# A change to a kernel

A Trainium2 kernel in Tile. Each change is traced through the code before it is run; then its result is given, and at the end why.

## The inputs

From the reference program:

~~~python
kernel_name = 'mk_seq_postln_d1_jaxref_r4_7253f3'
~~~

The reference program's inputs, by name, type and shape:

~~~text
L0_attn_x: float32 [8, 1024, 256]
L0_attn_Wq: float32 [256, 256]
L0_attn_bq: float32 [256]
L0_attn_Wk: float32 [256, 256]
L0_attn_bk: float32 [256]
L0_attn_Wv: float32 [256, 256]
L0_attn_bv: float32 [256]
L0_attn_Wo: float32 [256, 256]
L0_attn_bo: float32 [256]
L0_attn_ln_g: float32 [256]
L0_attn_ln_b: float32 [256]
L0_ffn_ln1_g: float32 [256]
L0_ffn_ln1_b: float32 [256]
L0_ffn_w1: float32 [1024, 256]
L0_ffn_b1: float32 [1024]
L0_ffn_ln2_g: float32 [1024]
L0_ffn_ln2_b: float32 [1024]
L0_ffn_w2: float32 [256, 1024]
L0_ffn_b2: float32 [256]
~~~

## The kernel

This version passes the check below. Parts that the changes do not touch are left out, as marked.

~~~python
from contextlib import ExitStack
import concourse.bass as bass
import concourse.tile as tile
from concourse import mybir
from concourse.masks import make_identity
from concourse._compat import with_exitstack
F32 = mybir.dt.float32
I32 = mybir.dt.int32
F32R = mybir.dt.float32r
AF = mybir.ActivationFunctionType
ALU = mybir.AluOpType
AX = mybir.AxisListType
P = 128
EPS = 1e-5
ROUND = 12582912.0
RSQRT_SEED = float(0x5F3759DF)
@with_exitstack
def attn_ffn_postln_kernel(
    ctx: ExitStack,
    tc: tile.TileContext,
    x: bass.AP,
    wqkv: bass.AP,
    wo: bass.AP,
    w1: bass.AP,
    w2: bass.AP,
    rows: bass.AP,
    cols: bass.AP,
    out: bass.AP,
):
    nc = tc.nc
    B, N, C = x.shape
    HID = w1.shape[1]
    D = 16
    H = C // D
    KC = C // P
    HC = HID // P
    NT = N // P
    G = 4
    NB = NT // G
    TB = G * P
    const = ctx.enter_context(tc.tile_pool(name="const", bufs=1))
    xpool = ctx.enter_context(tc.tile_pool(name="xpool", bufs=1))
    small = ctx.enter_context(tc.tile_pool(name="small", bufs=4))
    big = ctx.enter_context(tc.tile_pool(name="big", bufs=1))
    ps = ctx.enter_context(tc.tile_pool(name="ps", bufs=2, space=bass.MemoryType.PSUM))
# ... lines 46 to 61 stand in the diff
    nc.sync.dma_start(xs[0][:, G:NT, :], x0[:, G:NT, :])
    nc.scalar.dma_start(cols_sb, cols)
    nc.scalar.dma_start(wo_sb, wo.rearrange("(k p) o -> p k o", p=P))
    nc.scalar.dma_start(wqkv_sb[:, :, 2 * C :], w3[:, :, 2 * C :])
    nc.gpsimd.dma_start(
# ... lines 67 to 72 stand in the diff
    ln_g, ln_b = cols_sb[:, 0:2], cols_sb[:, 2:4]
    ln1_g, ln1_b = cols_sb[:, 4:6], cols_sb[:, 6:8]
    ln2_g, ln2_b = cols_sb[:, 8:16], cols_sb[:, 16:24]
    ident = const.tile([P, P], F32, name="ident")
# ... lines 77 to 82 stand in the diff
    nc.gpsimd.affine_select(
        out=mask3, in_=mask3, compare_op=ALU.is_ge, fill=0.0, base=0,
        pattern=[[-D, P // D], [0, D]], channel_multiplier=1,
    )
    nc.gpsimd.affine_select(
        out=mask3, in_=mask3, compare_op=ALU.is_ge, fill=0.0, base=D - 1,
        pattern=[[D, P // D], [0, D]], channel_multiplier=-1,
    )
    def finish_all(steps):
        while True:
            try:
                next(steps)
            except StopIteration as end:
                return end.value
    def rsqrt(v, name):
        n = v.shape[1]
        y = small.tile([P, 2 * NT], F32, tag="ny", name=f"ny_{name}")[:, :n]
        t = small.tile([P, 2 * NT], F32, tag="nt", name=f"nt_{name}")[:, :n]
        yi = y.bitcast(I32)
        nc.vector.tensor_scalar(yi, v.bitcast(I32), 1, None, ALU.logical_shift_right)
        yield
        nc.vector.tensor_scalar(yi, yi, -1.0, RSQRT_SEED, ALU.mult, ALU.add)
        for step in range(3):
            yield
            nc.vector.tensor_tensor(t, y, y, ALU.mult)
            yield
            nc.vector.scalar_tensor_tensor(t, t, -0.5, v, ALU.mult, ALU.mult)
            yield
            nc.vector.scalar_tensor_tensor(y, t, 1.5, y, ALU.add, ALU.mult)
# ... lines 112 to 132 stand in the diff
                yield last
# ... lines 134 to 143 stand in the diff
        nc.vector.tensor_reduce(one, part[:, : n // o], AX.X, ALU.add)
        yield
        total = ps.tile([P, TB], F32, tag="tp", bufs=2, name=f"total_{name}")
        nc.tensor.matmul(total[:, 0:1], ones, one, start=True, stop=True)
        mean = small.tile([P, 1], F32, tag="mean", name=f"mean_{name}")
        nc.vector.tensor_scalar(mean, total[:, 0:1], 1.0 / (P * n), 1e-5, ALU.mult, ALU.max)
# ... lines 150 to 225 stand in the diff
            nc.vector.tensor_scalar(
                wo_c[:, k, :], wo_sb[:, k, :], ln_g[:, k : k + 1], None, ALU.mult
            )
            nc.tensor.matmul(
                pm[:, 0:C], ones, wo_c[:, k, :], start=(k == 0), stop=(k == KC - 1)
            )
        for k in range(KC):
            nc.vector.scalar_tensor_tensor(
                wo_c[:, k, :], pm[:, 0:C], -1.0 / C, wo_c[:, k, :], ALU.mult, ALU.add
            )
    order = ctx.enter_context(tc.manual_schedule())
    blocks = [(b, g) for b in range(B) for g in range(NB)]
    xT, q, qT, ekT, ek, pa = {}, {}, {}, {}, {}, {}
    mb, z, mx, a0, aT, sT, sm = {}, {}, {}, {}, {}, {}, {}
    ys, mvo = {}, {}
    def x_of(i):
        b, g = blocks[i]
        return xs[b][:, g * G : (g + 1) * G, :]
    def turned(dst, src, k, name):
        pt = ps.tile([P, TB], F32, tag="tp", bufs=2, name=name)
        for t in range(G):
            nc.tensor.transpose(pt[:, t * P : (t + 1) * P], src[:, t, k * P : (k + 1) * P], ident)
        nc.scalar.copy(dst, pt)
    def turn_x(i, k):
        if i >= len(blocks):
            return
        if k == 0:
            xT[i] = big.tile([P, KC, TB], F32, tag="xT", bufs=2, name=f"xT_{i}")
        turned(xT[i][:, k, :], x_of(i), k, f"ptx_{i}_{k}")
    def keys(i, c):
        b, g = blocks[i]
        if g == 0 and c == 0:
            mb[b] = small.tile([P, NB, KC], F32, tag="mb", name=f"mb_{b}")
            z[b] = small.tile([P, NB, KC], F32, tag="z", name=f"z_{b}")
        if c == 0:
            mx[i] = small.tile([P, KC], F32, tag="mx", name=f"mx_{i}")
            ekT[i] = []
        pk = ps.tile([P, TB], F32, tag="w", bufs=4, name=f"pk_{i}_{c}")
        for k in range(KC):
            nc.tensor.matmul(
                pk, wqkv_sb[:, k, C + c * P : C + (c + 1) * P], xT[i][:, k, :],
                start=(k == 0), stop=(k == KC - 1),
            )
        nc.vector.tensor_reduce(mx[i][:, c : c + 1], pk, AX.X, ALU.max)
        ekT[i].append(pk)
    def keys_exp(i):
        b, g = blocks[i]
        nb = small.tile([P, KC], F32, tag="nb", name=f"nb_{i}")
        nc.vector.tensor_tensor(mb[b][:, g, :], mx[i], bkv[:, 0:KC], ALU.add)
        more(1)
        nc.vector.tensor_tensor(nb, bkv[:, 0:KC], mb[b][:, g, :], ALU.subtract)
        dst = big.tile([P, KC, TB], F32, tag="ekT", name=f"ekT_{i}")
        for c in range(KC):
            nc.scalar.activation(
                dst[:, c, :], ekT[i][c], AF.Exp, bias=nb[:, c : c + 1],
                accum_out=z[b][:, g, c : c + 1],
            )
        ekT[i] = dst
    def turn_keys(i, t):
        if t == 0:
            ek[i] = big.tile([P, G, C], F32, tag="ek", name=f"ek_{i}")
        pt = ps.tile([P, TB], F32, tag="tp", bufs=2, name=f"pte_{i}_{t}")
        for n in range(2):
            for c in range(KC):
                nc.tensor.transpose(
                    pt[:, (n * KC + c) * P : (n * KC + c + 1) * P],
                    ekT[i][:, c, (t + n) * P : (t + n + 1) * P], ident,
                )
        nc.scalar.copy(ek[i][:, t : t + 2, :].rearrange("p t c -> p (t c)"), pt)
    def queries(i, t):
        if t == 0:
            q[i] = big.tile([P, G, C], F32, tag="q", bufs=2, name=f"q_{i}")
        pq = ps.tile([P, 2, C], F32, tag="w", bufs=4, name=f"pq_{i}_{t}")
        for n in range(2):
            for k in range(KC):
                nc.tensor.matmul(
                    pq[:, n, :], xT[i][:, k, (t + n) * P : (t + n + 1) * P],
                    wqkv_sb[:, k, 0:C], start=(k == 0), stop=(k == KC - 1),
                )
        nc.vector.tensor_tensor(
            q[i][:, t : t + 2, :], pq, bq_b.unsqueeze(1).to_broadcast([P, 2, C]), ALU.add
# ... lines 307 to 309 left out
    def queries_max(i):
        qm = small.tile([P, G * H], F32, tag="qm", bufs=2, name=f"qm_{i}")
        nc.vector.tensor_reduce(qm, heads(i), AX.X, ALU.max)
        nc.gpsimd.tensor_tensor(
            heads(i), heads(i), qm.unsqueeze(2).to_broadcast([P, G * H, D]), ALU.subtract
# ... lines 315 to 317 left out
    def queries_sum(i):
        rq = small.tile([P, G * H], F32, tag="rq", bufs=2, name=f"rq_{i}")
        nc.vector.tensor_reduce(rq, heads(i), AX.X, ALU.add)
        more(1)
        nc.vector.reciprocal(rq, rq)
        nc.gpsimd.tensor_tensor(
            heads(i), heads(i), rq.unsqueeze(2).to_broadcast([P, G * H, D]), ALU.mult
        )
    def turn_queries(i, k):
        if not 0 <= i < len(blocks):
            return
        if k == 0:
            qT[i] = big.tile([P, KC, TB], F32, tag="qT", bufs=3, name=f"qT_{i}")
        turned(qT[i][:, k, :], q[i], k, f"ptq_{i}_{k}")
    def keys_x(i, c):
        if c == 0:
            pa[i] = ps.tile([P, KC, C], F32, tag="w", bufs=4, name=f"pa_{i}")
        for t in range(G):
            nc.tensor.matmul(
                pa[i][:, c, :], ek[i][:, t, c * P : (c + 1) * P], x_of(i)[:, t, :],
                start=(t == 0), stop=(t == G - 1),
            )
    def blocks_sum(b):
        m = small.tile([P, KC], F32, tag="m", name=f"m_{b}")
        nc.vector.tensor_tensor(m, mb[b][:, 0, :], mb[b][:, 1, :], ALU.max)
        e = small.tile([P, NB, KC], F32, tag="e", name=f"e_{b}")
        more(1)
        nc.vector.tensor_tensor(
            e, mb[b], m.unsqueeze(1).to_broadcast([P, NB, KC]), ALU.subtract
        )
        nc.scalar.activation(e, e, AF.Exp)
        return e, m
    def blocks_weights(b, e, m):
        nc.vector.tensor_tensor(z[b], z[b], e, ALU.mult)
        more(1)
        nc.vector.tensor_tensor(m, z[b][:, 0, :], z[b][:, 1, :], ALU.add)
        more(1)
        nc.vector.reciprocal(m, m)
        more(1)
        nc.vector.tensor_tensor(e, e, m.unsqueeze(1).to_broadcast([P, NB, KC]), ALU.mult)
    def first_block(b, e):
        for c in range(KC):
            nc.scalar.activation(
                a0[b][:, c, :], a0[b][:, c, :], AF.Copy, scale=e[:, 0, c : c + 1]
            )
    def second_block(b, e):
        for c in range(KC):
            nc.vector.scalar_tensor_tensor(
                a0[b][:, c, :], pa[2 * b + 1][:, c, :], e[:, 1, c : c + 1], a0[b][:, c, :],
                ALU.mult, ALU.add,
            )
    def state_turn(b):
        pt = ps.tile([P, TB], F32, tag="tp", bufs=2, name=f"pta_{b}")
        for k in range(KC):
            for c in range(KC):
                nc.tensor.transpose(
                    pt[:, (k * KC + c) * P : (k * KC + c + 1) * P],
                    a0[b][:, c, k * P : (k + 1) * P], ident,
                )
        aT[b] = big.tile([P, KC, C], F32, tag="aT", name=f"aT_{b}")
        nc.scalar.copy(aT[b].rearrange("p k c -> p (k c)"), pt)
    def state_values(b):
        pst = ps.tile([P, TB], F32, tag="tp", bufs=2, name=f"pst_{b}")
        sT[b] = big.tile([P, KC, P], F32, tag="sT", name=f"sT_{b}")
        for c in range(KC):
            for k in range(KC):
                nc.tensor.matmul(
                    pst[:, c * P : (c + 1) * P],
                    wqkv_sb[:, k, 2 * C + c * P : 2 * C + (c + 1) * P],
                    aT[b][:, k, c * P : (c + 1) * P], start=(k == 0), stop=(k == KC - 1),
                )
        for c in range(KC):
            nc.vector.scalar_tensor_tensor(
                sT[b][:, c, :], pst[:, c * P : (c + 1) * P], bkv[:, KC + c : KC + c + 1],
                mask, ALU.add, ALU.mult,
            )
    def state_out(b, c):
        if c == 0:
            sm[b] = big.tile([P, KC, P + C], F32, tag="sm", name=f"sm_{b}")
        pm = ps.tile([P, TB], F32, tag="tp", bufs=2, name=f"psm_{b}_{c}")
        s0, m0 = (0, P) if c == 0 else (C, 0)
        nc.tensor.transpose(pm[:, s0 : s0 + P], sT[b][:, c, :], ident)
        nc.tensor.matmul(
            pm[:, m0 : m0 + C], sT[b][:, c, :], wo_c[:, c, :], start=True, stop=True
        )
        nc.scalar.copy(sm[b][:, c, :], pm[:, 0 : P + C])
    def attend(i, t):
        if not 0 <= i < len(blocks):
            return
        b, g = blocks[i]
# ... lines 408 to 414 stand in the diff
                po[:, c * P : c * P + P + C], qT[i][:, c, t * P : (t + 1) * P],
                sm[b][:, c, :], start=(c == 0), stop=(c == KC - 1), skip_group_check=True,
            )
        o = big.tile([P, KC, P], F32, tag="o", bufs=4, name=f"o_{i}_{t}")
        nc.scalar.copy(o, po.rearrange("p (i c) -> p i c", c=P)[:, 0:4:3, :])
        nc.scalar.copy(ys[i][:, t, :], po[:, P : P + C])
        st = small.tile([P, 6], F32, tag="sto", name=f"sto_{i}_{t}")
        def rest():
            nc.vector.bn_stats(st, o.rearrange("p i c -> p (i c)"))
            yield
            nc.vector.bn_aggr(mvo[b][:, g * G + t, :], st)
        soon.append(rest())
    def norm(b, tiles):
        xb, n = xs[b], len(tiles)
        lo, hi = tiles[0], tiles[-1] + 1
        v = small.tile([P, 2 * NT], F32, tag="nv", name=f"nvo_{b}_{lo}")[:, :n]
        nc.vector.tensor_scalar(v, mvo[b][:, lo:hi, 1], EPS, None, ALU.add)
        yield
        rs = yield from rsqrt(v, f"o_{b}_{lo}")
        yield
        mv = small.tile([P, NT, 2], F32, tag="mvy", name=f"mvy_{b}_{lo}")[:, :n, :]
        late = []
        for t in tiles:
            nc.vector.scalar_tensor_tensor(
                xb[:, t, :], ys[2 * b + t // G][:, t % G, :], rs[:, t - lo : t - lo + 1],
                xb[:, t, :], ALU.mult, ALU.add,
            )
            yield
            st = small.tile([P, 6], F32, tag="st", name=f"st_y_{b}_{t}")
            nc.vector.bn_stats(st, xb[:, t, :])
            yield
            nc.vector.bn_aggr(mv[:, t - lo, :], st)
            yield
        v = small.tile([P, 2 * NT], F32, tag="nv", name=f"nvy_{b}_{lo}")[:, : 2 * n]
        nc.vector.tensor_scalar(v[:, :n], mv[:, :, 1], EPS, None, ALU.add)
        yield
        nc.vector.tensor_scalar(v[:, n:], mv[:, :, 1], 1.0 + EPS, EPS * EPS, ALU.mult, ALU.add)
        yield
        rs = yield from rsqrt(v, f"y_{b}_{lo}")
        yield
        sh = small.tile([P, NT], F32, tag="shy", name=f"shy_{b}_{lo}")[:, :n]
        nc.vector.scalar_tensor_tensor(sh, mv[:, :, 0], -1.0, rs[:, :n], ALU.mult, ALU.mult)
        rs2 = rs2_all[:, b * NT + lo : b * NT + hi]
        yield
        nc.vector.tensor_tensor(rs2, rs[:, n:], rs[:, :n], ALU.mult)
        yield
        nc.vector.tensor_tensor(rs2, rs2, v[:, :n], ALU.mult)
        for t in tiles:
# ... lines 463 to 474 stand in the diff
        rs2 = rs2_all[:, b * NT + g * G : b * NT + (g + 1) * G]
        nc.gpsimd.tensor_tensor(
            h0[i], x_of(i), rs2.unsqueeze(2).to_broadcast([P, G, C]), ALU.mult
        )
        nc.gpsimd.dma_start(
            x_of(i), bout.unsqueeze(1).to_broadcast([P, G, C]), accum_op=ALU.add
# ... lines 481 to 557 stand in the diff
                x_t, x_t, rs[:, t : t + 1], sh[:, t : t + 1], ALU.mult, ALU.add
            )
# ... lines 560 to 636 stand in the diff
                while queue and next(queue[0], soon) is soon:
                    queue.pop(0)
                if queue:
                    break
    def apply(n):
        for _ in range(n):
            if applies:
                x_t, sh, rs = applies.pop(0)
                nc.scalar.activation(x_t, x_t, AF.Identity, bias=sh, scale=rs)
    def slot():
        if ffn:
            next(slots, None)
    turn_x(0, 0)
    turn_x(0, 1)
    for i in range(len(blocks) + NB):
        real, ffn = i < len(blocks), i >= len(blocks)
        b, g = i // NB, i % NB
        first = g == 0 and b > 0
        if first:
            second_block(b - 1, e)
        if real:
            keys(i, 0)
        turn_x(i + 1, 0)
        apply(1)
        if first:
            state_turn(b - 1)
        slot()
        if real:
            keys(i, 1)
            keys_exp(i)
        if first:
            state_values(b - 1)
        slot()
        more(4)
        if real:
            queries(i, 0)
        next(prep, None)
        more(4)
        turn_x(i + 1, 1)
        if g == 1 and real:
            e, m = blocks_sum(b)
        if first:
            state_out(b - 1, 0)
            slot()
            state_out(b - 1, 1)
        else:
            attend(i - NB, 0)
        more(4)
        slot()
        if real:
            queries(i, 2)
            more(1)
            queries_max(i)
        if first:
            attend(i - NB, 0)
        more(4)
        if real:
            turn_keys(i, 0)
        if g == 1 and real:
            blocks_weights(b, e, m)
        attend(i - NB, 1)
        next(prep, None)
        more(6)
        slot()
        if real:
            turn_keys(i, 2)
        turn_queries(i - 1, 0)
        attend(i - NB, 2)
        apply(1)
        more(6)
        slot()
        if real:
            queries_exp(i)
            keys_x(i, 0)
        next(prep, None)
        more(6)
        turn_queries(i - 1, 1)
        apply(1)
        if real:
            queries_sum(i)
# ... lines 717 to 719 left out
        if real:
            keys_x(i, 1)
            if g == 0:
                a0[b] = big.tile([P, KC, C], F32, tag="a0", bufs=2, name=f"a0_{b}")
                nc.scalar.copy(a0[b], pa[i])
            nc.gpsimd.dma_start(
                x_of(i), crow.unsqueeze(1).to_broadcast([P, G, C]), accum_op=ALU.add
# ... lines 727 to 730 left out
        if i > 0:
            next(prep, None)
        if b == B:
            later.append(norm(B - 1, range(g * G, (g + 1) * G)))
        elif g == 1 and b > 0:
            later.append(norm(b - 1, range(NT)))
        if i == len(blocks) - 2:
            for _ in prep:
                pass
            next(slots)
    for _ in slots:
        more(8)
        apply(2)
    while soon or later or applies:
        more(1)
        apply(1)
_OUT_SHAPE = (8, 1024, 256)
def kernel(**inputs):
# ... lines 749 to 751 left out
    from concourse import mybir as _mybir
    from concourse.bass_utils import run_bass_kernel_spmd as _run
    a = {name: _np.asarray(v) for name, v in inputs.items()}
    at = {name[len("L0_attn_"):]: v for name, v in a.items() if name.startswith("L0_attn_")}
    ff = {name[len("L0_ffn_"):]: v for name, v in a.items() if name.startswith("L0_ffn_")}
    laid = {
# ... lines 758 to 762 left out
        "rows": _np.concatenate([at["bq"], at["bk"], at["bv"], at["bo"], ff["b2"], ff["b1"]]),
        "cols": _np.concatenate(
            [at["ln_g"], at["ln_b"], ff["ln1_g"], ff["ln1_b"], ff["ln2_g"], ff["ln2_b"]]
# ... lines 766 to 769 left out
    for name, v in laid.items():
        v = _np.ascontiguousarray(v)
        arrays[f"in_{name}_dram"] = v
        args.append(nc.dram_tensor(f"in_{name}_dram", v.shape, _mybir.dt.from_np(v.dtype), kind="ExternalInput").ap())
    args.append(nc.dram_tensor("out_0_dram", _OUT_SHAPE, _mybir.dt.float32, kind="ExternalOutput").ap())
# ... lines 775 to 778 left out
~~~

## The check

Each version is built for the chip and then run in the instruction-level simulator with its race detector on. The run must end, and the outputs must be finite and agree with the reference within bounds. A version can fail by a data race, a semaphore race, a deadlock, NaN or inf, wrong values, a read of memory that it has not written, or a refusal by the build. The simulator fills memory that was never written with NaN and refuses most reads of bytes that still belong to an earlier tile. Tile gives a tile its slot at its first write; tiles of one tag take their slots in the order in which the code first writes them, while other ready work may be reordered; a deadlock over slots is found when the kernel is built.

## Change 1, to the kernel above

~~~diff
--- before.py
+++ after.py
@@ -46,16 +46,17 @@
     wqkv_sb = const.tile([P, KC, 3 * C], F32, name="wqkv_sb")
     wo_sb = const.tile([P, KC, C], F32, name="wo_sb")
     t1 = const.tile([P, KC, HID], F32R, name="t1")
-    t2 = const.tile([P, HC, C], F32R, name="t2")
+    t2 = const.tile([P, HC, C + 2], F32R, name="t2")
     rows_sb = const.tile([P, 3, C], F32, name="rows_sb")
     cols_sb = const.tile([P, cols.shape[1]], F32, name="cols_sb")
     xs = [xpool.tile([P, NT, C], F32, tag=f"x{b}", name=f"x{b}") for b in range(B)]
     x0 = x[0].rearrange("(p t) c -> p t c", p=P)
     w3 = wqkv.rearrange("(k p) o -> p k o", p=P)
     bkv = const.tile([P, 2 * KC], F32, name="bkv")
+    b1 = const.tile([P, HC], F32, name="b1")
     nc.sync.dma_start(xs[0][:, 0:G, :], x0[:, 0:G, :])
     nc.scalar.dma_start(wqkv_sb[:, :, C : 2 * C], w3[:, :, C : 2 * C])
-    with nc.allow_non_contiguous_dma("two vectors of 256"):
+    with nc.allow_non_contiguous_dma("vectors of 512 and 1024"):
         nc.gpsimd.dma_start(bkv, rows[C : 3 * C].rearrange("(i p) -> p i", p=P))
     nc.scalar.dma_start(wqkv_sb[:, :, 0:C], w3[:, :, 0:C])
     nc.gpsimd.dma_start(rows_sb[:, 0, :], rows[0:C].partition_broadcast(P))
@@ -67,6 +68,8 @@
         rows_sb[:, 1:3, :].rearrange("p a c -> p (a c)"),
         rows[3 * C : 5 * C].partition_broadcast(P),
     )
+    with nc.allow_non_contiguous_dma("vectors of 512 and 1024"):
+        nc.gpsimd.dma_start(b1, rows[5 * C :].rearrange("(i p) -> p i", p=P))
     for b in range(1, B):
         nc.sync.dma_start(xs[b], x[b].rearrange("(p t) c -> p t c", p=P))
     bq_b, bo_b, b2_b = rows_sb[:, 0, :], rows_sb[:, 1, :], rows_sb[:, 2, :]
@@ -77,6 +80,9 @@
     make_identity(nc, ident)
     ones = const.tile([P, P], F32, name="ones")
     nc.vector.memset(ones, 1.0)
+    pick = const.tile([2, 2, P], F32, name="pick")
+    for i in range(2):
+        nc.vector.tensor_scalar(pick[:, i, :], ones[:2, :], ident[:2, i : i + 1], None, ALU.mult)
     mask = const.tile([P, P], F32, name="mask")
     nc.gpsimd.memset(mask, 1.0)
     mask3 = mask.rearrange("p (h d) -> p h d", d=D)
@@ -112,21 +118,20 @@
         return y
     gs1 = const.tile([P, KC], F32, name="gs1")
     inv2 = const.tile([P, 1], F32, name="inv2")
-    brow = const.tile([P, HID], F32R, name="brow")
-    ones_r = const.tile([P, P], F32R, name="ones_r")
+    bh = const.tile([P, HC], F32, name="bh")
+    shift = const.tile([P, 1], F32, name="shift")
+    gm = const.tile([P, HC], F32, name="gm")
     g2sum = const.tile([P, C], F32, name="g2sum")
     bout = const.tile([P, C], F32, name="bout")
-    nc.vector.memset(ones_r.bitcast(F32), 1.0)
     def quantise(w, t_sb, inv, name):
-        t_all = t_sb.rearrange("p a b -> p (a b)")
-        n = t_all.shape[1]
+        n = w.shape[0] // P * w.shape[1]
         o = min(w.shape[1], 512)
         def pieces(what):
             for k in range(w.shape[0] // P):
                 for c in range(0, w.shape[1], o):
                     piece = big.tile([P, TB], F32, tag="hA", bufs=4, name=f"{what}_{name}_{k}_{c}")
                     nc.sync.dma_start(piece[:, :o], w[k * P : (k + 1) * P, c : c + o])
-                    yield k * w.shape[1] + c, piece[:, :o]
+                    yield k, c, piece[:, :o]
         def ahead(it):
             last = next(it)
             for piece in it:
@@ -134,10 +139,10 @@
                 last = piece
             yield last
         part = small.tile([P, 8], F32, tag="part", name=f"part_{name}")
-        for i, piece in ahead(pieces("wm")):
+        for i, (k, c, piece) in enumerate(ahead(pieces("wm"))):
             yield
             nc.vector.tensor_reduce(
-                part[:, i // o : i // o + 1], piece, AX.X, ALU.add, apply_absolute_value=True
+                part[:, i : i + 1], piece, AX.X, ALU.add, apply_absolute_value=True
             )
         yield
         one = small.tile([P, 1], F32, tag="one", name=f"one_{name}")
@@ -150,76 +155,77 @@
         scale = small.tile([P, 1], F32, tag="scale", name=f"scale_{name}")
         nc.vector.reciprocal(scale, mean)
         nc.vector.reciprocal(inv, scale)
-        for i, piece in ahead(pieces("wq")):
+        for k, c, piece in ahead(pieces("wq")):
             yield
             nc.vector.tensor_scalar(piece, piece, scale, 1.0, ALU.mult, ALU.min)
             nc.vector.tensor_scalar(piece, piece, -1.0, ROUND, ALU.max, ALU.add)
-            nc.vector.tensor_scalar(t_all[:, i : i + o], piece, ROUND, None, ALU.subtract)
-    def spread(made, cols, vec, name):
-        if not made:
-            made.append(big.tile([P, HC, P], F32, tag="h0", bufs=2, name=f"col_{name}"))
-        for j in cols:
-            nc.vector.tensor_scalar(made[0][:, j, :], ones, vec[:, j : j + 1], None, ALU.mult)
-        return made[0]
+            nc.vector.tensor_scalar(t_sb[:, k, c : c + o], piece, ROUND, None, ALU.subtract)
+    def rows_of(w, vecs, n, name):
+        m = vecs(0).shape[1]
+        pr = ps.tile([P, TB], F32, tag="tp", bufs=2, name=f"pr_{name}")
+        for j in range(n):
+            nc.tensor.matmul(pr[:m, :C], vecs(j), w(j), start=(j == 0), stop=(j == n - 1))
+        row = big.tile([P, TB], F32, tag="hA", bufs=4, name=f"row_{name}")[:m, :C]
+        nc.vector.tensor_copy(row, pr[:m, :C])
+        yield
+        pb = ps.tile([P, 2, C], F32, tag="tp", bufs=2, name=f"pb_{name}")
+        for i in range(m):
+            nc.tensor.matmul(
+                pb[:, i, :], pick[:m, i, :], row, start=(i == 0), stop=(i == m - 1),
+                skip_group_check=True,
+            )
+        return pb
     def prepare1():
         inv1 = const.tile([P, 1], F32, name="inv1")
         yield from quantise(w1, t1, inv1, "w1")
         nc.vector.tensor_scalar(gs1, ln1_g, inv1, None, ALU.mult)
-        sel = const.tile([P, 1], F32, name="sel")
-        nc.vector.tensor_tensor(sel, ident[:, 0:1], ident[:, 1:2], ALU.subtract)
-        for j in range(0, HID, 512):
-            yield
-            b1_b = big.tile([P, TB], F32, tag="hA", bufs=4, name=f"b1_{j}")
-            nc.sync.dma_start(
-                b1_b, rows[5 * C + j : 5 * C + j + TB].partition_broadcast(P)
-            )
-            col = spread([], range(KC), ln1_b, f"1_{j}")
-            yield
-            pb = ps.tile([P, TB], F32, tag="tp", bufs=2, name=f"pb_{j}")
+        yield
+        pb = ps.tile([P, TB], F32, tag="tp", bufs=2, name="pb1")
+        for j in range(HC):
             for k in range(KC):
                 nc.tensor.matmul(
-                    pb, col[:, k, :], t1[:, k, j : j + 512].bitcast(F32),
-                    start=(k == 0), stop=(k == KC - 1),
+                    pb[:, j : j + 1], t1[:, k, j * P : (j + 1) * P].bitcast(F32),
+                    ln1_b[:, k : k + 1], start=(j == 0 and k == 0),
+                    stop=(j == HC - 1 and k == KC - 1), skip_group_check=True,
                 )
-            full = b1_b
-            nc.vector.scalar_tensor_tensor(full, pb, inv1, b1_b, ALU.mult, ALU.add)
-            yield
-            hi = big.tile([P, TB], F32R, tag="hA", bufs=4, name=f"hi_{j}")
-            nc.vector.tensor_copy(hi, full)
-            nc.vector.tensor_scalar(full, full, ident[:, 1:2], None, ALU.mult)
-            nc.vector.scalar_tensor_tensor(
-                brow[:, j : j + 512], hi.bitcast(F32), sel, full, ALU.mult, ALU.add
-            )
+        nc.vector.scalar_tensor_tensor(bh, pb[:, 0:HC], inv1, b1, ALU.mult, ALU.add)
     def prepare2():
         yield from quantise(w2, t2, inv2, "w2")
-        for i, vec in enumerate((ln2_g, ln2_b)):
-            made = []
-            for j in range(0, HC, 2):
+        yield
+        gb = cols_sb[:, 8:24].rearrange("p (v j) -> p v j", v=2)
+        pg = yield from rows_of(
+            lambda j: t2[:, j, :C].bitcast(F32), lambda j: gb[:, :, j], HC, "2"
+        )
+        nc.vector.tensor_copy(g2sum, pg[:, 0, :])
+        nc.vector.scalar_tensor_tensor(bout, pg[:, 1, :], inv2, b2_b, ALU.mult, ALU.add)
+        yield
+        power = const.tile([P, HC], F32, name="power")
+        nc.vector.tensor_scalar(
+            power.bitcast(I32), ln2_g.bitcast(I32), -0x800000, None, ALU.bitwise_and
+        )
+        nc.vector.tensor_scalar(
+            gm.bitcast(I32), ln2_g.bitcast(I32), 0x7FFFFF, 0x3F800000,
+            ALU.bitwise_and, ALU.bitwise_or,
+        )
+        inv = const.tile([P, HC], F32, name="inv_gm")
+        nc.vector.reciprocal(inv, gm)
+        nc.vector.tensor_copy(t2[:, :, C], inv)
+        nc.vector.tensor_tensor(t2[:, :, C + 1], inv, t2[:, :, C].bitcast(F32), ALU.subtract)
+        for j in range(HC):
+            if j % 2 == 0:
                 yield
-                col = spread(made, (j, j + 1), vec, f"2_{i}")
-            yield
-            pg = ps.tile([P, TB], F32, tag="tp", bufs=2, name=f"ps2_{i}")
-            for j in range(HC):
-                nc.tensor.matmul(
-                    pg[:, 0:C], col[:, j, :], t2[:, j, :].bitcast(F32),
-                    start=(j == 0), stop=(j == HC - 1),
-                )
-            if i == 0:
-                nc.vector.tensor_copy(g2sum, pg[:, 0:C])
-            else:
-                nc.vector.scalar_tensor_tensor(bout, pg[:, 0:C], inv2, b2_b, ALU.mult, ALU.add)
+            nc.vector.tensor_scalar(
+                t2[:, j, :C], t2[:, j, :C].bitcast(F32), power[:, j : j + 1], None, ALU.mult
+            )
     rs2_all = const.tile([P, B * NT], F32, name="rs2_all")
     wo_c = const.tile([P, KC, C], F32, name="wo_c")
     crow = const.tile([P, C], F32, name="crow")
     def prepare0():
         yield
-        col = spread([], range(KC), ln_b, "0")
-        pc = ps.tile([P, TB], F32, tag="tp", bufs=2, name="ps_crow")
-        for k in range(KC):
-            nc.tensor.matmul(
-                pc[:, 0:C], col[:, k, :], wo_sb[:, k, :], start=(k == 0), stop=(k == KC - 1)
-            )
-        nc.vector.tensor_tensor(crow, pc[:, 0:C], bo_b, ALU.add)
+        pc = yield from rows_of(
+            lambda k: wo_sb[:, k, :], lambda k: ln_b[:, k : k + 1], KC, "0"
+        )
+        nc.vector.tensor_tensor(crow, pc[:, 0, :], bo_b, ALU.add)
         yield
         pm = ps.tile([P, TB], F32, tag="tp", bufs=2, name="ps_mean")
         for k in range(KC):
@@ -408,7 +414,7 @@
         if g == 0 and t == 0:
             mvo[b] = small.tile([P, NT, 2], F32, tag="mvo", name=f"mvo_{b}")
         if t == 0:
-            ys[i] = big.tile([P, G, C], F32, tag="y", bufs=5, name=f"y_{i}")
+            ys[i] = big.tile([P, G, C], F32, tag="y", bufs=4, name=f"y_{i}")
         po = ps.tile([P, TB], F32, tag="o", bufs=2, name=f"po_{i}_{t}")
         for c in range(KC):
             nc.tensor.matmul(
@@ -463,12 +469,8 @@
             applies.append(
                 (xb[:, t, :], sh[:, t - lo : t - lo + 1], rs[:, t - lo : t - lo + 1])
             )
-    SLOTS = len(blocks) * HC
-    LEAD = HC + 3
-    h0, hT, h, u, pf, mv, rs, sc, ms = {}, {}, {}, {}, {}, {}, {}, {}, {}
-    def halves(hi, lo, src, gain):
-        nc.scalar.activation(hi, src, AF.Copy, scale=gain)
-        nc.vector.scalar_tensor_tensor(lo, src, gain, hi.bitcast(F32), ALU.mult, ALU.subtract)
+    RING = (("xT", 2), ("xT", 2), ("ekT", 1), ("ek", 1), ("q", 2), ("q", 2), ("qT", 3), ("qT", 3), ("qT", 3))
+    h0, hT, ph, u, sq, sums, sn, pf, mv, rs, sc, ms = {}, {}, {}, {}, {}, {}, {}, {}, {}, {}, {}, {}
     def enter(i):
         b, g = blocks[i]
         h0[i] = big.tile([P, G, C], F32, tag="h0", bufs=2, name=f"h0_{i}")
@@ -481,77 +483,117 @@
         )
     def turn_input(i, k):
         if k == 0:
-            tag, bufs = ("xT", 2) if i % 2 == 0 else ("qT", 3)
             hT[i] = [
-                big.tile([P, KC, TB], F32R, tag=tag, bufs=bufs, name=f"hT_{i}_{s}")
-                for s in range(2)
+                big.tile([P, KC, TB], F32R, tag="hA", bufs=4, name=f"hT_{i}_{n}") for n in range(2)
             ]
-        pt = ps.tile([P, TB], F32, tag="tp", bufs=2, name=f"pth_{i}_{k}")
+        pt = ps.tile([P, TB], F32, tag="tp", name=f"pth_{i}_{k}")
         for t in range(G):
             nc.tensor.transpose(
                 pt[:, t * P : (t + 1) * P], h0[i][:, t, k * P : (k + 1) * P], ident
             )
-        halves(hT[i][0][:, k, :], hT[i][1][:, k, :], pt, gs1[:, k : k + 1])
-    def hidden(m):
-        i, t, half = m // HC, m % HC // 2, m % 2
-        if half == 0:
-            if t == 0:
-                h[i] = []
-                mv[i] = small.tile([P, 2 * G, 2], F32, tag="mvh", name=f"mvh_{i}")
-                if i == 0:
-                    nc.vector.memset(mv[i][:, :G, :], 1.0)
-            tag, bufs = ("hA", 4) if i % 2 == 0 else ("y", 5)
-            h[i].append(big.tile([P, HID], F32, tag=tag, bufs=bufs, name=f"h_{i}_{t}"))
-            h[i, t] = small.tile([P, 2], F32, tag="total", name=f"total_{i}_{t}")
-        cols_j = slice(half * 512, (half + 1) * 512)
-        ph = ps.tile([P, TB], F32, tag="w", bufs=4, name=f"ph_{m}")
+        gain, (hi, lo) = gs1[:, k : k + 1], hT[i]
+        nc.scalar.activation(hi[:, k, :], pt, AF.Copy, scale=gain)
+        nc.vector.scalar_tensor_tensor(
+            lo[:, k, :], pt, gain, hi[:, k, :].bitcast(F32), ALU.mult, ALU.subtract
+        )
+    def hidden(n):
+        i, j = n // HC, n % HC
+        tag, bufs = ("w", 4) if n < 6 else (("o", 2), ("o", 2), ("tp", 2))[n % 3]
+        ph[n] = ps.tile([P, TB], F32, tag=tag, bufs=bufs, name=f"ph_{n}")
         for s in range(2):
             for k in range(KC):
                 nc.tensor.matmul(
-                    ph, hT[i][s][:, k, t * P : (t + 1) * P], t1[:, k, cols_j],
-                    start=(s == 0 and k == 0), stop=False,
+                    ph[n], t1[:, k, j * P : (j + 1) * P], hT[i][s][:, k, :],
+                    start=(s == 0 and k == 0), stop=(s == 1 and k == KC - 1),
                 )
-        nc.tensor.matmul(ph, ones_r, brow[:, cols_j], start=False, stop=True)
-        nc.scalar.activation(
-            h[i][t][:, cols_j], ph, AF.Gelu, accum_out=h[i, t][:, half : half + 1]
-        )
-        if half == 1:
-            nc.vector.tensor_scalar(
-                mv[i][:, G + t, 0:1], h[i, t][:, 0:1], h[i, t][:, 1:2], -1.0 / HID,
-                ALU.add, ALU.mult,
-            )
-    def squares(i, t):
-        sq = big.tile([P, HID], F32, tag="sq", name=f"sq_{i}_{t}")
-        nc.scalar.activation(
-            sq, h[i][t], AF.Square, bias=mv[i][:, G + t, 0:1], accum_out=mv[i][:, G + t, 1:2]
-        )
-    def turn(s):
-        i, j = s // HC, s % HC
-        tag, bufs = (("q", 2), ("ekT", 1), ("q", 2), ("ek", 1))[s % 4]
-        u[s] = big.tile([P, 2, TB], F32R, tag=tag, bufs=bufs, name=f"u_{s}")
-        pt = ps.tile([P, TB], F32, tag="tp", bufs=2, name=f"pt2_{s}")
+        nc.scalar.activation(ph[n], ph[n], AF.Gelu, bias=bh[:, j : j + 1])
+        tag, bufs = RING[n % len(RING)]
+        u[n] = big.tile([P, 2, TB], F32R, tag=tag, bufs=bufs, name=f"u_{n}")
+        nc.scalar.activation(u[n][:, 0, :], ph[n], AF.Copy, scale=gm[:, j : j + 1])
+    def lower(n):
+        j = n % HC
+        nc.vector.scalar_tensor_tensor(
+            u[n][:, 1, :], ph[n], gm[:, j : j + 1], u[n][:, 0, :].bitcast(F32),
+            ALU.mult, ALU.subtract,
+        )
+    def squares(n):
+        i, j = n // HC, n % HC
+        sq[n] = big.tile([P, TB], F32, tag="sq", bufs=3, name=f"sq_{n}")
+        nc.scalar.activation(sq[n], ph[n], AF.Square, bias=shift)
+        if j == 1:
+            sums[i] = big.tile([P, TB], F32, tag="sums", bufs=2, name=f"sums_{i}")
+        if j > 0:
+            first = sq[n - 1] if j == 1 else sums[i]
+            nc.gpsimd.tensor_tensor(sums[i], first, sq[n], ALU.add)
+    def sum_squares(i):
+        pq = ps.tile([P, TB], F32, tag="tp", name=f"psq_{i}")
         for t in range(G):
-            nc.tensor.transpose(
-                pt[:, t * P : (t + 1) * P], h[i][t][:, j * P : (j + 1) * P], ident
-            )
-        halves(u[s][:, 0, :], u[s][:, 1, :], pt, ln2_g[:, j : j + 1])
-    def product(s):
-        i, j = s // HC, s % HC
+            nc.tensor.matmul(
+                pq[:, t : t + 1], sums[i][:, t * P : (t + 1) * P], ones[:, 0:1],
+                start=(t == 0), stop=(t == G - 1), skip_group_check=True,
+            )
+        sn[i] = small.tile([P, G], F32, tag="sn", name=f"sn_{i}")
+        nc.vector.tensor_scalar(sn[i], pq[:, 0:G], 1.0 / HID, EPS, ALU.mult, ALU.add)
+    def product(n):
+        i, j = n // HC, n % HC
         if j == 0:
             pf[i] = [
-                ps.tile([P, 2, C], F32, tag="o", bufs=2, name=f"pf_{i}_{n}") for n in range(2)
+                ps.tile([P, C + 2], F32, tag="w", bufs=4, name=f"pf_{i}_{t}") for t in range(G)
             ]
         for t in range(G):
-            for n in range(2):
+            for s in range(2):
                 nc.tensor.matmul(
-                    pf[i][t // 2][:, t % 2, :], u[s][:, n, t * P : (t + 1) * P], t2[:, j, :],
-                    start=(j == 0 and t % 2 == 0 and n == 0),
-                    stop=(j == HC - 1 and n == 1), skip_group_check=True,
+                    pf[i][t], u[n][:, s, t * P : (t + 1) * P], t2[:, j, :],
+                    start=(j == 0 and s == 0), stop=(j == HC - 1 and s == 1),
                 )
-    def finish(i, mean, rs):
+    def scales(i):
+        if i == 0:
+            mv[-1] = small.tile([P, G, 2], F32, tag="mvf", name="mvf_none")
+            nc.vector.memset(mv[-1], 1.0)
+        v = small.tile([P, 2 * G], F32, tag="nv", name=f"nv_f_{i}")
+        nc.vector.tensor_scalar(v[:, :G], mv[i - 1][:, :, 1], EPS, None, ALU.add)
+        yield
+        total = small.tile([P, G], F32, tag="total", name=f"total_{i}")
+        for t in range(G):
+            nc.vector.tensor_copy(total[:, t : t + 1], pf[i][t][:, C : C + 1])
+            yield
+        for t in range(G):
+            nc.vector.tensor_tensor(
+                total[:, t : t + 1], total[:, t : t + 1], pf[i][t][:, C + 1 : C + 2], ALU.add
+            )
+            yield
+        dev = small.tile([P, G], F32, tag="dev", name=f"dev_{i}")
+        nc.vector.tensor_scalar(dev, total, 1.0 / HID, shift, ALU.mult, ALU.add)
+        yield
+        nc.vector.scalar_tensor_tensor(dev, dev, -1.0, dev, ALU.mult, ALU.mult)
+        yield
+        nc.vector.tensor_tensor(v[:, G:], sn[i], dev, ALU.add)
+        yield
+        rs[i] = yield from rsqrt(v, f"f_{i}")
+        yield
+        sc[i] = small.tile([P, G], F32, tag="sc", name=f"sc_{i}")
+        nc.vector.tensor_scalar(sc[i], rs[i][:, G:], inv2, None, ALU.mult)
+        yield
+        ms[i] = small.tile([P, G], F32, tag="ms", name=f"ms_{i}")
+        nc.vector.scalar_tensor_tensor(ms[i], total, -1.0 / HID, sc[i], ALU.mult, ALU.mult)
+    def output(i, t):
+        x_t = x_of(i)[:, t, :]
+        nc.vector.scalar_tensor_tensor(
+            x_t, pf[i][t][:, :C], sc[i][:, t : t + 1], x_t, ALU.mult, ALU.add
+        )
+    def add_mean(i, t):
+        x_t = x_of(i)[:, t, :]
+        nc.vector.scalar_tensor_tensor(x_t, g2sum, ms[i][:, t : t + 1], x_t, ALU.mult, ALU.add)
+    def result_stats(i, t):
+        if t == 0:
+            mv[i] = small.tile([P, G, 2], F32, tag="mvf", name=f"mvf_{i}")
+        st = small.tile([P, 6], F32, tag="st", name=f"st_f_{i}_{t}")
+        nc.vector.bn_stats(st, x_of(i)[:, t, :])
+        nc.vector.bn_aggr(mv[i][:, t, :], st)
+    def finish(i, rs):
         b, g = blocks[i]
         sh = small.tile([P, G], F32, tag="sh", name=f"sh_{i}")
-        nc.vector.scalar_tensor_tensor(sh, mean, -1.0, rs, ALU.mult, ALU.mult)
+        nc.vector.scalar_tensor_tensor(sh, mv[i][:, :, 0], -1.0, rs, ALU.mult, ALU.mult)
         for t in range(G):
             x_t = x_of(i)[:, t, :]
             nc.gpsimd.tensor_scalar(
@@ -560,77 +602,76 @@
         nc.sync.dma_start(
             out[b].rearrange("(p t) c -> p t c", p=P)[:, g * G : (g + 1) * G, :], x_of(i)
         )
-    def add_mean(i, t):
-        x_t = x_of(i)[:, t, :]
-        nc.vector.scalar_tensor_tensor(x_t, g2sum, ms[i][:, t : t + 1], x_t, ALU.mult, ALU.add)
-    def result_stats(i, t):
-        if i == len(blocks) - 1 and t == 0:
-            mv[i + 1] = small.tile([P, 2 * G, 2], F32, tag="mvh", name=f"mvh_{i + 1}")
-        st = small.tile([P, 6], F32, tag="st", name=f"st_f3_{i}_{t}")
-        nc.vector.bn_stats(st, x_of(i)[:, t, :])
-        nc.vector.bn_aggr(mv[i + 1][:, t, :], st)
-    def norms(s):
-        i, j = s // HC, s % HC
-        if j in (0, 1) and i > 0:
-            result_stats(i - 1, 2 * j)
-            result_stats(i - 1, 2 * j + 1)
-        if i == len(blocks):
-            return
-        if j == 2:
-            v = small.tile([P, 2 * G], F32, tag="nv", name=f"nv_f_{i}")
-            nc.vector.tensor_scalar(v[:, :G], mv[i][:, :G, 1], EPS, None, ALU.add)
-            nc.vector.tensor_scalar(v[:, G:], mv[i][:, G:, 1], 1.0 / HID, EPS, ALU.mult, ALU.add)
-            rs[i] = finish_all(rsqrt(v, f"f_{i}"))
-        if j == 3:
-            if i > 0:
-                finish(i - 1, mv[i][:, :G, 0], rs[i][:, :G])
-            sc[i] = small.tile([P, G], F32, tag="sc", name=f"sc_{i}")
-            nc.vector.tensor_scalar(sc[i], rs[i][:, G:], inv2, None, ALU.mult)
-            ms[i] = small.tile([P, G], F32, tag="ms", name=f"ms_{i}")
-            nc.vector.tensor_tensor(ms[i], sc[i], mv[i][:, G:, 0], ALU.mult)
-        if j in (4, 5):
-            add_mean(i, 2 * j - 8)
-            add_mean(i, 2 * j - 7)
-    def outputs(i):
-        for t in range(G):
-            x_t = x_of(i)[:, t, :]
-            nc.vector.scalar_tensor_tensor(
-                x_t, pf[i][t // 2][:, t % 2, :], sc[i][:, t : t + 1], x_t, ALU.mult, ALU.add
-            )
-    def ffn_slots():
+    def ffn_units():
+        CHUNKS = len(blocks) * HC
+        held = small.tile([P, HC], F32, tag="held", bufs=1, name="held")
+        one = small.tile([P, 1], F32, tag="one", name="one_shift")
+        made = iter(range(CHUNKS))
+        todo = []
+        def H():
+            n = next(made, None)
+            if n is not None:
+                hidden(n)
+            if todo:
+                squares(todo.pop(0))
+            if n is not None:
+                todo.append(n)
+            return n
         enter(0)
         yield
+        nc.scalar.activation(held, bh, AF.Gelu, accum_out=one)
         turn_input(0, 0)
         turn_input(0, 1)
-        for s in range(-LEAD, SLOTS):
-            yield
-            m = s + LEAD
-            if m < SLOTS:
-                if m % HC == 0 and m // HC + 1 < len(blocks):
-                    enter(m // HC + 1)
-                hidden(m)
-                if m % HC in (5, 6) and m // HC + 1 < len(blocks):
-                    turn_input(m // HC + 1, m % HC - 5)
-            if 0 <= s + 2 < SLOTS:
-                turn(s + 2)
-            if m % 2 == 0 and 2 <= m < SLOTS + 2:
-                squares((m - 2) // HC, (m - 2) % HC // 2)
-            if s >= 0:
-                norms(s)
-                product(s)
-                if s % HC == HC - 1:
-                    outputs(s // HC)
-        norms(SLOTS)
-        norms(SLOTS + 1)
+        enter(1)
+        yield
+        pk = ps.tile([P, TB], F32, tag="tp", name="pshift")
+        nc.tensor.matmul(pk[:, 0:1], ones, one, start=True, stop=True)
+        nc.vector.tensor_scalar(shift, pk[:, 0:1], -1.0 / HID, None, ALU.mult)
+        low = None
+        for n in range(7):
+            new = H()
+            yield
+            if low is not None:
+                lower(low)
+            low = new
+            if n in (3, 5):
+                turn_input(1, (n - 3) // 2)
+        for i in range(len(blocks)):
+            p = iter(range(i * HC, (i + 1) * HC))
+            for what in "PPHePHPaPHbPHsPcHPdHHH":
+                if what == "P":
+                    product(next(p))
+                elif what == "H":
+                    new = H()
+                    if low is not None:
+                        lower(low)
+                    low = new
+                elif what == "e" and i + 2 < len(blocks):
+                    enter(i + 2)
+                elif what in "ab" and i + 2 < len(blocks):
+                    turn_input(i + 2, "ab".index(what))
+                elif what == "s":
+                    sum_squares(i)
+                elif what == "d":
+                    finish_all(scales(i))
+                    if i > 0:
+                        finish(i - 1, rs[i][:, :G])
+                    for t in range(G):
+                        output(i, t)
+                    for t in range(G):
+                        add_mean(i, t)
+                    for t in range(G):
+                        result_stats(i, t)
+                yield
         last = len(blocks) - 1
         v = small.tile([P, 2 * NT], F32, tag="nv", name="nv_last")[:, :G]
-        nc.vector.tensor_scalar(v, mv[last + 1][:, :G, 1], EPS, None, ALU.add)
-        finish(last, mv[last + 1][:, :G, 0], finish_all(rsqrt(v, "last")))
+        nc.vector.tensor_scalar(v, mv[last][:, :, 1], EPS, None, ALU.add)
+        finish(last, finish_all(rsqrt(v, "last")))
     def preparations():
         yield from prepare0()
         yield from prepare1()
         yield from prepare2()
-    prep, soon, later, applies, slots = preparations(), [], [], [], ffn_slots()
+    prep, soon, later, applies, slots = preparations(), [], [], [], ffn_units()
     def more(n):
         for _ in range(n):
             for queue in (soon, later):
~~~

### Trace

1. Hunks in order.
   - Setup: `t2` grows to `[P, HC, C + 2]`; `b1` is a new tile with its own DMA; `pick` `[2, 2, P]` is new.
   - `bh`, `shift` and `gm` replace `brow` and `ones_r`; `quantise` indexes by `k, c`.
   - `rows_of` replaces `spread`; `prepare0/1/2` are rewritten, `prepare0` and `prepare2` around it.
   - Tag `y` drops from 5 to 4 bufs.
   - The FFN is rebuilt with the hidden axis on partitions: `ph` on tags w/o/tp, `u` on `RING`, `sq` with 3 bufs, `sums` with 2, `pf` as four `w` tiles, a `finish` without its `mean` argument, and new `scales`, `output`, `ffn_units`.

2. Sizes: B=8, N=1024, C=256, HID=1024, so KC=2, HC=8, NT=8, G=4, NB=2, 16 blocks, 128 chunks. SBUF change: `sq` 4→6 KiB, `sums` +4, `pick` +1, `y` −4, `brow` −4, `ones_r` −0.5. That is about +2.5 KiB. The large pools come to about 64 KiB (x), 100 KiB (big) and 30 KiB (const), below 208 KiB. PSUM is tp 2 + w 4 + o 2 = 8 banks; `pf` rows take 258·4 = 1032 B, inside a bank.

3. `b1` and `bh`. `rows[5 * C :]` holds the 1024 values of b1, laid out `p i`. In `prepare1`, `pb[:, j]` is t1's column block times `ln1_b`. Do single-column groups sharing one bank lose sums? Only (j=0, k=0) starts. It clears the bank's bits, so k=0 of each later column overwrites and k=1 adds, as the Trainium skill's PSUM page describes for disjoint columns. Correct.

4. `quantise`: w1 gives 4 pieces of 512 and w2 gives 8 of 256; n=2048 in both, so `part[:, : n // o]` covers exactly 4 and 8 written columns. No unwritten column is reduced.

5. `rows_of`: `pr[:2]` holds the two row vectors. `pick[p, i, :]` equals `ident[p, i]`, so the second matmul broadcasts row i to all partitions. i=1 has no start and overwrites cleared columns. With m=1 only `pb[:, 0, :]` is read. Is `crow` written before the first `crow` DMA, now that one more yield stands in `prepare0`? Iteration 0 prints three `next(prep, None)`: the first stops at the opening yield, the second after `row`, the third writes `crow`. The DMA comes later in the same iteration. `wo_c` follows in iteration 1, before `state_out` in iteration 2. The margin is one call, and it holds.

6. Gain split: `power` keeps sign and exponent of `ln2_g`, `gm` its mantissa in [1, 2). `-0x800000`, `0x7FFFFF` and `0x3F800000` are all exact in fp32 as well as integers, and the views are I32. u = h·gm and t2 is scaled by power, so the product carries `ln2_g`. Columns C and C+1 hold 1/gm as a rounded part and its remainder; their sums give Σh. `g2sum` and `bout` read t2 before the scaling, in program order. A zero gain gives power 0 and gm 1, so the reciprocal is finite.

7. Variance: `shift` is minus the mean of gelu(bh). `sn` = Σ(h+shift)²/HID + EPS, and `dev` becomes −(mean+shift)². The sum is var + EPS. `ms` = −mean·sc multiplies `g2sum`. Algebra agrees.

8. Unit order. Seven H first (0–6), then per block "PPHePHPaPHbPHsPcHPdHHH", which has 8 P and 8 H. Block 0: P0 P1 H7 P2 H8 P3 P4 H9 P5 H10 P6 H11 P7 H12–14. `u[n]` reuses the slot of `u[n-9]`: H11 needs P2, H14 needs P5, H15 (after P8, P9) needs P6. All earlier. `lower(n)` comes with H(n+1): P6 follows H7, P14 follows H15. In block 15, H127 is followed by empty H calls; the first of them lowers 127 and squares it, before P127.

9. PSUM reuse. `ph` 0–5 use w; `ph[5]` is squared in H6 and lowered in that unit's tail, before P0 first writes `pf`. Next, 6 o, 7 o, 8 tp, 9 o: when H9 comes, 6 and 7 are squared and lowered. Between H6 and H7 `attend(15, …)` also wants an o bank; could this close a cycle? `po` is read by ACT copies at once, and its bank returns to the free pool while `ph[6]` keeps the other. H7 takes the free one. With tp, `ph[8]` holds one while `pth` or `psq` passes through the other and is evacuated at once. `pf[1]` needs `output(0)` in "d", ahead of P8.

10. `RING` against attention: `q` slots for u4 and u5. With slots counted from the printed calls, H4 is the sixth of iteration 16, when only `q[15]` is still needed. H5 follows `turn_queries(15, 1)`. qT for u6 and u7 takes the two slots not held by `qT[15]`; H8 comes after several single-letter units, near or past the end of iteration 17. Lines 717–719 and 727–730 are left out, so the place of `attend(15, 3)` is not shown.

11. Other tags. hA: `hT[i+2]` at "a" needs `hT[i]`, last read by H(8i+7), the block's first H. h0: `enter(i+2)` follows `turn_input(i)`. `sums[i]` is complete at H(8i+8), ahead of "s". y with 4: `ys[2b+2]` needs the first half of `norm(b-1)`, about 25 steps, with two iterations of over 30 `more` steps each, minus 8 for `soon`. That suffices.

12. Operands: `lower`, `output` and the `total` adds have one PSUM input each; GpSimd reads only SBUF (`sq`, `sums`). ACT in place on `ph` writes fp32 to PSUM. F32R operands are written as F32R. `mv[-1]` is memset before its read, and `mv[i-1]` comes from the preceding "d".

13. Forecast: no fault was found. The riskiest access is `ph[6]`/`ph[7]` sharing the o banks with the last `attend` calls; the order `squares(todo.pop(0))` then `lower(low)` inside one unit closes it. Some doubt remains over the hidden lines and slot waits, which would show as a deadlock.

Verdict before the run: it passes the check (chance of passing: 75 in 100).

### Result

The version passed the check.

## Why change 1 passed

A near version deadlocked:

~~~text
DeadlockException: Deadlock detected!
Tile pf_0_3_3194 (needed by I-3201, InstMatmult from kernel.py::545) is waiting for a slot of tag 'w' of pool 'ps' (bufs=4); all of that tag's slots are held by pf_0_0_3191, pf_0_1_3192, pf_0_2_3193, ph_6_3179.
If the tiles on a line above must be live at the same time, raise bufs= for their tag or give some of them another tag.
  line 816, in kernel: with _tile.TileContext(nc) as tc:
~~~

From that version to this one:

~~~diff
--- before.py
+++ after.py
@@ -499,5 +499,5 @@
     def hidden(n):
         i, j = n // HC, n % HC
-        tag, bufs = ("w", 4) if i == 0 else (("o", 2), ("o", 2), ("tp", 2))[n % 3]
+        tag, bufs = ("w", 4) if n < 6 else (("o", 2), ("o", 2), ("tp", 2))[n % 3]
         ph[n] = ps.tile([P, TB], F32, tag=tag, bufs=bufs, name=f"ph_{n}")
         for s in range(2):
~~~

The tightest place is the handover of the four `w` banks of PSUM from the hidden tiles to `pf_0_0` to `pf_0_3`. When block 0 opens with `PP`, H has run for n = 0 to 6. `squares(6)` and `lower(6)`, the last readers of `ph[6]`, come only with H7, and H7 stands after both P units.

The line `("w", 4) if n < 6` therefore makes `ph[5]` the last hidden tile on `w`. `squares(5)` runs inside H6 and `lower(5)` runs when the generator resumes, before `product(0)`. All four slots can then be freed by code that precedes `pf`.

The near version had `if i == 0`, which also put `ph_6` and `ph_7` on `w`. Its message shows the result: `pf_0_3` waits for a slot held by `pf_0_0`, `pf_0_1`, `pf_0_2` and `ph_6`. The three `pf` tiles are held until `scales` and `output` at "d", and `ph_6` until H7, both later in the code than the waiting matmul. With the new line, `6 % 3` and `7 % 3` send those tiles to `o`.

The deciding rule is that tiles of one tag get slots in the order of first writes, a slot frees only after its last reader, and under `tc.manual_schedule()` each engine keeps the order of the code, so that the later readers of `ph_6` cannot run ahead here; the slot order comes from the check's description, the held slots from the message.

On a chip. No chip run of this version is shown, and a pass in the simulator leaves that open.

The trace in hindsight. Step 9 decided it, with `ph[5]` read out before P0 and n = 6 on `o`.

Step 2 is false: "about +2.5 KiB" should be about −1.5 KiB (+2 `sq`, +4 `sums`, +1 `pick`, −4 `y`, −4 `brow`, −0.5 `ones_r`). "30 KiB (const)" comes to about 35 KiB. The limit is still not reached.

Step 9's "lowered in that unit's tail" is false: in the first seven trips a `yield` stands between `H()` and `lower(low)`, so `lower(5)` runs in the next unit, still before P0.

Step 5's "margin is one call" is too generous: of the printed calls the third writes `crow`, and none to spare is printed before the DMA, though the order it found is right.

Step 10 rested on left-out lines for the later slot counts, and step 11 on a rough count for `y`. The pass settles the slot doubts of steps 10, 11 and 13 for the build.

To carry over. When a change reuses one PSUM tag for a pipeline's early tiles and then for accumulators that fill all its slots, list which early tiles still have readers coded after the accumulators' first write.
